# A change to a kernel

A Trainium2 kernel in raw Bass for eight cores. Each change is traced through the code before it is run; then its result is given, and at the end why.

## The inputs

From the reference program:

~~~python
kernel_name = 'mk_prb_d1_jaxref_4096_d99dc6'
def setup_inputs(seed: int = 0):
    np.random.seed(seed)
    _w = jnp.asarray
    def _L0_attn_setup():
        import jax, jax.numpy as jnp
        import numpy as np
        import math
        NUM_HEADS = 32
        HEAD_DIM = 128
        HIDDEN = NUM_HEADS * HEAD_DIM
        BATCH = 2
        SEQ = 2048
        def _alibi_slopes(n_heads):
            closest_pow2 = 2 ** math.floor(math.log2(n_heads))
            base = 2.0 ** (-2.0 ** (-(math.log2(closest_pow2) - 3)))
            slopes = [base ** i for i in range(1, closest_pow2 + 1)]
            if closest_pow2 != n_heads:
                extra_base = 2.0 ** (-2.0 ** (-(math.log2(2 * closest_pow2) - 3)))
                n_extra = min(closest_pow2, n_heads - closest_pow2)
                slopes += [extra_base ** i for i in range(1, 2 * n_extra + 1, 2)]
            return jnp.asarray(slopes, dtype=jnp.float32)
        key = jax.random.key(seed)
        k1, k2, k3, k4 = jax.random.split(key, 4)
        hidden_states = jax.random.normal(k1, (BATCH, SEQ, HIDDEN), dtype=jnp.float32)
        Wq = jax.random.normal(k2, (HIDDEN, HIDDEN), dtype=jnp.float32) * 0.02
        Wkv = jax.random.normal(k3, (HIDDEN, 2 * HEAD_DIM), dtype=jnp.float32) * 0.02
        Wo = jax.random.normal(k4, (HIDDEN, HIDDEN), dtype=jnp.float32) * 0.02
        return {'hidden_states': hidden_states, 'Wq': Wq, 'Wkv': Wkv, 'Wo': Wo}
    _L0_attn_in = _L0_attn_setup()
    def _L0_ffn_setup():
        import jax, jax.numpy as jnp
        import numpy as np
        BLOCK = 32
        key = jax.random.key(seed)
        k1, k2, k3 = jax.random.split(key, 3)
        B, S, I, O = (2, 2048, 4096, 4096)
        A = jax.random.normal(k1, (B, S, I), dtype=jnp.float32)
        w_q = jax.random.randint(k2, (O, I), 0, 255, dtype=jnp.int32)
        scales = jax.random.uniform(k3, (O, I // BLOCK), dtype=jnp.float32) * 0.05
        return {'A': A, 'w_q': w_q, 'scales': scales}
    _L0_ffn_in = _L0_ffn_setup()
    _d = {
        "L0_attn_hidden_states": _L0_attn_in["hidden_states"],
        "L0_attn_Wq": _L0_attn_in["Wq"],
        "L0_attn_Wkv": _L0_attn_in["Wkv"],
        "L0_attn_Wo": _L0_attn_in["Wo"],
        "L0_ffn_w_q": _L0_ffn_in["w_q"],
        "L0_ffn_scales": _L0_ffn_in["scales"],
    }
    _x0 = _d["L0_attn_hidden_states"]
    _d["L0_attn_hidden_states"] = jax.random.normal(jax.random.fold_in(jax.random.key(seed), 1), (4, 2048, 4096), dtype=_x0.dtype)
    del _x0
    return _d
~~~

## The kernel

This version passes the check below.

~~~python
import math
from contextlib import ExitStack
import numpy as np
import ml_dtypes
import concourse.bass as bass
import concourse.mybir as mybir
from concourse.bass_utils import run_bass_kernel_spmd
F32 = mybir.dt.float32
BF16 = mybir.dt.bfloat16
I32 = mybir.dt.int32
AF = mybir.ActivationFunctionType
ALU = mybir.AluOpType
B, S, D = 4, 2048, 4096
NH, HD = 32, 128
NT = 16
NOB = D // 128
ATT_SCALE = 1.0 / math.sqrt(HD)
BIG = 3.0e38
def _alibi_slopes(n_heads):
    cp2 = 2 ** math.floor(math.log2(n_heads))
    base = 2.0 ** (-2.0 ** (-(math.log2(cp2) - 3)))
    slopes = [base ** i for i in range(1, cp2 + 1)]
    if cp2 != n_heads:
        eb = 2.0 ** (-2.0 ** (-(math.log2(2 * cp2) - 3)))
        ne = min(cp2, n_heads - cp2)
        slopes += [eb ** i for i in range(1, 2 * ne + 1, 2)]
    return slopes
SLOPES = [float(s) for s in _alibi_slopes(NH)]
def pos_of(j):
    return 3 - j if j < 4 else j
def j_at(p):
    return 3 - p if p < 4 else p
def key_slot(t):
    return 2 * j_at(t) if t < 8 else 2 * (t - 8) + 1
def load_blocks(half):
    return [2 * j_at(p) + half for p in range(8)] + [2 * i + 1 - half for i in range(8)]
ORDER = [7, 0, 6, 1, 5, 2, 4, 3]
ITEMS = [(h, j) for h in range(NH) for j in ORDER]
NI = len(ITEMS)
LAG = 4
NORM = 2
def chunks_of(j):
    n = 256 * (j + 1)
    return [(0, n)] if n <= 1024 else [(0, 1024), (1024, n)]
def groups_of(j):
    n = 2 * j + 2
    return [(0, n)] if n <= 8 else [(0, n // 2), (n // 2, n)]
CH0, GR0 = [0], [0]
for _h, _j in ITEMS:
    CH0.append(CH0[-1] + len(chunks_of(_j)))
    GR0.append(GR0[-1] + len(groups_of(_j)))
NCH, NGR = CH0[NI], GR0[NI]
Q_FILL = {4: [(0, 0)], 6: [(1, 0)], 8: [(0, 1)], 9: [(1, 1)], 10: [(2, 0)], 11: [(2, 1)],
          12: [(3, 0)], 13: [(3, 1)], 15: [(4, 0)], 16: [(4, 1)]}
NH1 = 5
QG = []
for _t in range(NT + 1):
    QG += Q_FILL.get(_t, [])
NQ1 = len(QG)
QG += [(h, qc) for h in range(NH1, NH) for qc in range(2)]
QIDX = {g: i for i, g in enumerate(QG)}
PAIR = 9
QSTEPS = (len(QG) - NQ1) // 2 * PAIR
def q_done(h):
    return max(QIDX[(h, 0)], QIDX[(h, 1)]) + 1
def q_upto(g):
    if g < 0:
        return 0
    p, r = g // PAIR, g % PAIR + 1
    return min((len(QG) - NQ1) * 32, 64 * p + (r * 8 if r <= 4 else 32 + (r - 4) * 32 // 5))
FF0 = QSTEPS + 4
NSTEP = NI + LAG + 1
def f_upto(g):
    if g < NI:
        return max(0, (g + 1 - FF0) * 32 // (NI - FF0))
    return 32 + (g + 1 - NI) * 32 // (NSTEP - NI)
def build_rel(half):
    out = np.zeros((128, 2048), dtype=np.float64)
    qi = np.arange(128)[:, None]
    for s in range(16):
        off = (s // 2 * 2 + half if s % 2 == 0 else s // 2 * 2 + 1 - half) * 128
        k = off + np.arange(128)[None, :] - (14 + half) * 128 - qi
        out[:, s * 128:(s + 1) * 128] = np.where(k <= 0, k, -1e30)
    return out.astype(np.float32)
BASE = 16512
O_XNT = BASE
O_QAT = O_XNT + 65536
O_KT = O_QAT + 65536
O_VT = O_KT + 4096
O_WQ = O_VT + 4096
O_R = O_WQ + 16384
O_SB = O_R + 8192
O_PB = O_SB + 12288
O_PT = O_PB + 12288
O_SM = O_PT + 18432
def build_nc():
    nc = bass.Bass("TRN2", target_bir_lowering=False)
    x_d = nc.dram_tensor("x", [S, D], F32, kind="ExternalInput").ap()
    xT_d = nc.dram_tensor("xT", [D, 1024], F32, kind="ExternalInput").ap()
    wq_d = nc.dram_tensor("wq", [NH, 128, 32 * 128], F32, kind="ExternalInput").ap()
    wkv_d = nc.dram_tensor("wkv", [128, 32 * 256], F32, kind="ExternalInput").ap()
    wo_d = nc.dram_tensor("wo", [NOB, 128, 32 * 128], F32, kind="ExternalInput").ap()
    wqi_d = nc.dram_tensor("wqi", [NOB, 128, 32 * 128], I32, kind="ExternalInput").ap()
    scales_d = nc.dram_tensor("scales", [128, D], F32, kind="ExternalInput").ap()
    ident_d = nc.dram_tensor("ident", [128, 128], F32, kind="ExternalInput").ap()
    rel_d = nc.dram_tensor("rel", [128, 2048], F32, kind="ExternalInput").ap()
    out_d = nc.dram_tensor("out", [D, 1024], F32, kind="ExternalOutput").ap()
    at = nc.alloc_sbuf_tensor_at
    xnt = at("xnt", [128, 32 * 1024], BF16, offset=O_XNT)
    qat = at("qat", [128, NH * 1024], BF16, offset=O_QAT)
    kt = at("kt", [128, 2048], BF16, offset=O_KT)
    vt = at("vt", [128, 2048], BF16, offset=O_VT)
    wqs = at("wqs", [128, 2 * D], BF16, offset=O_WQ)
    xblk = at("xblk", [128, 3 * D], F32, offset=O_QAT + 8 * 2048)
    xn_tm = at("xn_tm", [128, 2 * D], BF16, offset=O_R)
    wkvb = at("wkvb", [128, 32 * 256], BF16, offset=O_R + 16384)
    xnto = at("xnto", [128, 2 * D], BF16, offset=O_R + 32768)
    knat = at("knat", [128, 2 * 128], BF16, offset=O_R + 49152)
    rel = at("rel_s", [128, 2048], F32, offset=O_R)
    sb = at("sb", [128, 3072], F32, offset=O_SB)
    pb = at("pb", [128, 2 * 2048 + 2 * 1024], BF16, offset=O_PB)
    pt = at("pt", [128, 18 * 512], BF16, offset=O_PT)
    wit = [at("wit0", [128, D], BF16, offset=O_WQ), at("wit1", [128, D], BF16, offset=O_R),
           at("wit2", [128, D], BF16, offset=O_PB)]
    wot = [at("wot0", [128, D], BF16, offset=O_WQ + 8192), at("wot1", [128, D], BF16, offset=O_SB),
           at("wot2", [128, D], BF16, offset=O_PT), at("wot3", [128, D], BF16, offset=O_PT + 8192)]
    xo = [at("xo0", [128, 1024], F32, offset=O_SB + 8192), at("xo1", [128, 1024], F32, offset=O_PB + 8192),
          at("xo2", [128, 1024], F32, offset=O_KT)]
    ident = at("ident_s", [128, 128], BF16, offset=O_SM)
    sct = at("sct", [128, 3 * 128], F32, offset=O_SM + 256)
    lnst = at("lnst", [128, 2 * 48], F32, offset=O_SM + 1792)
    lnag = at("lnag", [128, 2 * 2], F32, offset=O_SM + 2176)
    lnmv = at("lnmv", [128, 2 * 4], F32, offset=O_SM + 2208)
    mx = at("mx", [128, 4 * 2], F32, offset=O_SM + 2240)
    sm = at("sm", [128, 4], F32, offset=O_SM + 2272)
    rc = at("rc", [128, 4], F32, offset=O_SM + 2304)
    with ExitStack() as stk:
        sem = lambda name: stk.enter_context(nc.semaphore(name))
        ld = [sem(f"ld{i}") for i in range(3)]
        ident_ld = sem("ident_ld")
        wkv_ld = sem("wkv_ld")
        rel_ld = sem("rel_ld")
        sc_ld = [sem(f"sc_ld{i}") for i in range(3)]
        wq_ld = [sem(f"wq_ld{i}") for i in range(2)]
        wo_ld = [sem(f"wo_ld{i}") for i in range(4)]
        wi_ld = [sem(f"wi_ld{i}") for i in range(3)]
        xt_ld = [sem(f"xt_ld{i}") for i in range(3)]
        so = [sem(f"so{i}") for i in range(3)]
        ln_step = sem("ln_step")
        ln_var = sem("ln_var")
        ln_std = sem("ln_std")
        ln_ok = sem("ln_ok")
        xn_ok = sem("xn_ok")
        tr_ok = sem("tr_ok")
        xe_ok = sem("xe_ok")
        kv_ok = sem("kv_ok")
        ke_ok = sem("ke_ok")
        kt_ok = sem("kt_ok")
        kte_ok = sem("kte_ok")
        q_ok = sem("q_ok")
        qa_ok = sem("qa_ok")
        qv_ok = sem("qv_ok")
        sc_ok = sem("sc_ok")
        mx_ok = sem("mx_ok")
        ex_ok = sem("ex_ok")
        rc_ok = sem("rc_ok")
        pn_ok = sem("pn_ok")
        pt_ok = sem("pt_ok")
        pe_ok = sem("pe_ok")
        av_ok = sem("av_ok")
        ao_ok = sem("ao_ok")
        d0_ok = sem("d0_ok")
        dq_ok = sem("dq_ok")
        of_ok = sem("of_ok")
        oo_ok = sem("oo_ok")
        cmb_ok = sem("cmb_ok")
        st1 = ExitStack()
        en = st1.enter_context
        psKV = en(nc.psum_tensor("psKV", [128, 1024], F32))
        psKT = en(nc.psum_tensor("psKT", [128, 1024], BF16))
        en(nc.psum_tensor("ps_pad", [128, 512], F32))
        psT = en(nc.psum_tensor("psT", [128, 2048], BF16))
        psV = en(nc.psum_tensor("psV", [128, 512], F32))
        psQ = en(nc.psum_tensor("psQ", [128, 512], F32))
        st1.close()
        st2 = ExitStack()
        psS = st2.enter_context(nc.psum_tensor("psS", [128, 2048], F32))
        st2.close()
        st3 = ExitStack()
        psE = st3.enter_context(nc.psum_tensor("psE", [128, 4096], F32))
        st3.close()
        def q_bank(i):
            return psV if i < NQ1 and i % 2 == 1 else psQ
        def p_slice(g, n):
            p0 = g // 2 % 2 * 2048 if g % 2 == 0 else 4096 + g // 2 % 2 * 1024
            return pb[:, p0:p0 + n]
        def s_slice(g, a, b):
            s0 = 0 if g % 2 == 0 else 2048
            return sb[:, s0 + a:s0 + b]
        def e_bank(ob, half):
            bank = ((7, 1), (2, 3))[ob % 2][half]
            return psE[:, bank * 512:(bank + 1) * 512]
        def sync_program(e):
            for t in range(NT):
                if t >= 3:
                    e.wait_ge(xn_ok, t - 2)
                s = 2 - t % 3
                e.dma_start(out=xblk[:, s * D:(s + 1) * D], in_=x_d[t * 128:(t + 1) * 128, :]).then_inc(ld[t % 3], 16)
            for ob in range(3):
                e.dma_start(out=sct[:, ob * 128:(ob + 1) * 128],
                            in_=scales_d[:, ob * 128:(ob + 1) * 128]).then_inc(sc_ld[ob], 16)
            e.wait_ge(tr_ok, 4 * 15)
            e.dma_start(out=rel[:], in_=rel_d).then_inc(rel_ld, 16)
            for ob in range(NOB + 1):
                if ob < NOB:
                    if ob >= 3:
                        e.wait_ge(so[ob % 3], 16 * (ob // 3))
                    if ob == 0:
                        e.wait_ge(ex_ok, NI)
                    if ob == 1:
                        e.wait_ge(pt_ok, NGR)
                    if ob == 2:
                        e.wait_ge(sc_ok, NCH)
                    e.dma_start(out=xo[ob % 3][:], in_=xT_d[ob * 128:(ob + 1) * 128, :]).then_inc(xt_ld[ob % 3], 16)
                    if ob + 3 < NOB:
                        if ob == 0:
                            e.wait_ge(d0_ok, 4)
                        else:
                            e.wait_ge(dq_ok, ob)
                        e.dma_start(out=sct[:, (ob % 3) * 128:(ob % 3 + 1) * 128],
                                    in_=scales_d[:, (ob + 3) * 128:(ob + 4) * 128]).then_inc(sc_ld[ob % 3], 16)
                if ob >= 1:
                    o = ob - 1
                    e.wait_ge(cmb_ok, 2 * (o + 1))
                    e.dma_start(out=out_d[o * 128:(o + 1) * 128, :], in_=xo[o % 3][:]).then_inc(so[o % 3], 16)
            for i in range(3):
                e.wait_ge(so[i], 16 * ((NOB - i + 2) // 3))
        def gpsimd_program(e):
            e.dma_start(out=ident[:], in_=ident_d).then_inc(ident_ld, 16)
            e.wait_ge(ld[0], 16)
            e.dma_start(out=wkvb[:], in_=wkv_d).then_inc(wkv_ld, 16)
            e.wait_ge(ld[2], 16)
            for h in range(NH):
                if h >= 2:
                    e.wait_ge(q_ok, q_done(h - 2))
                e.dma_start(out=wqs[:, (h % 2) * D:(h % 2 + 1) * D], in_=wq_d[h]).then_inc(wq_ld[h % 2], 16)
            e.wait_ge(q_ok, q_done(NH - 2))
            e.dma_start(out=wit[0][:], in_=wqi_d[0]).then_inc(wi_ld[0], 16)
            e.wait_ge(q_ok, q_done(NH - 1))
            e.dma_start(out=wot[0][:], in_=wo_d[0]).then_inc(wo_ld[0], 16)
            e.wait_ge(mx_ok, NCH)
            e.dma_start(out=wit[1][:], in_=wqi_d[1]).then_inc(wi_ld[1], 16)
            e.wait_ge(ex_ok, NI)
            e.dma_start(out=wot[1][:], in_=wo_d[1]).then_inc(wo_ld[1], 16)
            e.wait_ge(pt_ok, NGR)
            e.dma_start(out=wit[2][:], in_=wqi_d[2]).then_inc(wi_ld[2], 16)
            e.wait_ge(av_ok, 2 * NH)
            for ob in range(2, 4):
                e.dma_start(out=wot[ob][:], in_=wo_d[ob]).then_inc(wo_ld[ob], 16)
            for ob in range(3, NOB):
                e.wait_ge(of_ok, ob - 2)
                e.dma_start(out=wit[ob % 3][:], in_=wqi_d[ob]).then_inc(wi_ld[ob % 3], 16)
                if ob + 1 < NOB:
                    e.wait_ge(oo_ok, ob - 2)
                    e.dma_start(out=wot[(ob + 1) % 4][:], in_=wo_d[ob + 1]).then_inc(wo_ld[(ob + 1) % 4], 16)
        def vector_program(e):
            def ln_stats(t):
                s, b2 = 2 - t % 3, t % 2
                e.wait_ge(ld[t % 3], 16 * (t // 3 + 1))
                for c in range(8):
                    ins = e.bn_stats(lnst[:, b2 * 48 + c * 6:b2 * 48 + (c + 1) * 6],
                                     xblk[:, s * D + c * 512:s * D + (c + 1) * 512])
                ins.then_inc(ln_step, 1)
                e.wait_ge(ln_step, 3 * t + 1)
                if t >= 2:
                    e.wait_ge(xn_ok, t - 1)
                e.bn_aggr(lnag[:, b2 * 2:(b2 + 1) * 2], lnst[:, b2 * 48:(b2 + 1) * 48]).then_inc(ln_step, 1)
                e.wait_ge(ln_step, 3 * t + 2)
                e.tensor_scalar(lnmv[:, b2 * 4:b2 * 4 + 1], lnag[:, b2 * 2 + 1:b2 * 2 + 2],
                                1e-5, None, ALU.add).then_inc(ln_var, 1)
                e.wait_ge(ln_std, t + 1)
                e.reciprocal(lnmv[:, b2 * 4 + 2:b2 * 4 + 3], lnmv[:, b2 * 4 + 1:b2 * 4 + 2]).then_inc(ln_step, 1)
                e.wait_ge(ln_step, 3 * t + 3)
                e.scalar_tensor_tensor(lnmv[:, b2 * 4 + 3:b2 * 4 + 4], lnag[:, b2 * 2:b2 * 2 + 1], -1.0,
                                       lnmv[:, b2 * 4 + 2:b2 * 4 + 3], ALU.mult, ALU.mult).then_inc(ln_ok, 1)
            def kv_evict(t):
                e.wait_ge(kv_ok, t + 1)
                if t >= 2:
                    e.wait_ge(kt_ok, t - 1)
                k0 = t % 2 * 512
                s = key_slot(t)
                e.tensor_copy(knat[:, t % 2 * 128:(t % 2 + 1) * 128], psKV[:, k0:k0 + 128])
                e.tensor_copy(vt[:, s * 128:(s + 1) * 128], psKV[:, k0 + 128:k0 + 256]).then_inc(ke_ok, 1)
            def kt_evict(t):
                s = key_slot(t)
                e.wait_ge(kt_ok, t + 1)
                e.tensor_copy(kt[:, s * 128:(s + 1) * 128], psKT[:, t % 2 * 128:(t % 2 + 1) * 128]).then_inc(kte_ok, 1)
            ln_stats(0)
            for t in range(NT + 1):
                if t + 1 < NT:
                    ln_stats(t + 1)
                if t >= 2:
                    kt_evict(t - 2)
                if t >= 1:
                    kv_evict(t - 1)
            kt_evict(NT - 1)
            def q_evict(i):
                h, qc = QG[i]
                e.wait_ge(q_ok, i + 1)
                e.tensor_scalar(qat[:, h * 1024 + qc * 512:h * 1024 + (qc + 1) * 512], psQ[:],
                                ATT_SCALE / SLOPES[h], None, ALU.mult).then_inc(qv_ok, 1)
            def row_min(g, k):
                h, j = ITEMS[g]
                c = CH0[g] + k
                a, b = chunks_of(j)[k]
                n = 256 * (j + 1)
                e.wait_ge(sc_ok, c + 1)
                if k == 0 and g >= 2:
                    e.wait_ge(ex_ok, g - 1)
                if c == 0:
                    e.wait_ge(rel_ld, 16)
                if k == 1:
                    e.wait_ge(mx_ok, c)
                prev = BIG if k == 0 else mx[:, g % 4 * 2:g % 4 * 2 + 1]
                e.tensor_tensor_reduce(s_slice(g, a, b), psS[:, c % 2 * 1024:c % 2 * 1024 + b - a],
                                       rel[:, 2048 - n + a:2048 - n + b], -SLOPES[h], prev, ALU.add, ALU.min,
                                       mx[:, g % 4 * 2 + k:g % 4 * 2 + k + 1]).then_inc(mx_ok, 1)
            def row_reciprocal(g):
                e.wait_ge(ex_ok, g + 1)
                e.reciprocal(rc[:, g % 4:g % 4 + 1], sm[:, g % 4:g % 4 + 1]).then_inc(rc_ok, 1)
            def normalise(g):
                n = 256 * (ITEMS[g][1] + 1)
                e.wait_ge(rc_ok, g + 1)
                e.tensor_scalar(p_slice(g, n), p_slice(g, n), rc[:, g % 4:g % 4 + 1], None,
                                ALU.mult).then_inc(pn_ok, 1)
            def av_evict(i):
                h, lo = i // 2, i % 2
                q0 = h * 1024 + (0 if lo else 512)
                e.wait_ge(av_ok, i + 1)
                e.tensor_copy(qat[:, q0:q0 + 512], psV[:]).then_inc(ao_ok, 1)
            def dequant_part(k):
                e.wait_ge(wi_ld[0], 16)
                e.wait_ge(sc_ld[0], 16)
                w = wit[0][:, k * 1024:(k + 1) * 1024].rearrange("p (t c) -> p t c", c=128)
                sc = bass.AP(sct, 0, [[3 * 128, 128], [0, 8], [1, 128]])
                e.scalar_tensor_tensor(w, w, 128.0, sc, ALU.subtract, ALU.mult).then_inc(d0_ok, 1)
            for g in range(NSTEP):
                for i in range(NQ1, len(QG)):
                    if q_upto(g - 2) < (i - NQ1 + 1) * 32 <= q_upto(g - 1):
                        q_evict(i)
                if g < NI:
                    row_min(g, 0)
                if NORM <= g < NI + NORM:
                    row_reciprocal(g - NORM)
                if g < NI and len(chunks_of(ITEMS[g][1])) == 2:
                    row_min(g, 1)
                if NORM <= g < NI + NORM:
                    normalise(g - NORM)
                if g >= 8 and g % 8 == LAG - 1:
                    av_evict(2 * (g // 8 - 1))
                if g >= 8 and g % 8 == LAG:
                    av_evict(2 * (g // 8 - 1) + 1)
                if QSTEPS <= g < QSTEPS + 4:
                    dequant_part(g - QSTEPS)
            def dequant(ob):
                b3 = ob % 3
                e.wait_ge(wi_ld[b3], 16 * (ob // 3 + 1))
                e.wait_ge(sc_ld[b3], 16 * (ob // 3 + 1))
                w = wit[b3][:].rearrange("p (t c) -> p t c", c=128)
                sc = bass.AP(sct, b3 * 128, [[3 * 128, 128], [0, 32], [1, 128]])
                e.scalar_tensor_tensor(w, w, 128.0, sc, ALU.subtract, ALU.mult).then_inc(dq_ok, 1)
            def combine(ob, half):
                xt = xo[ob % 3][:, half * 512:(half + 1) * 512]
                if ob == 0:
                    e.wait_ge(oo_ok, 1)
                else:
                    e.wait_ge(of_ok, ob + 1)
                e.wait_ge(xt_ld[ob % 3], 16 * (ob // 3 + 1))
                e.tensor_tensor(xt, e_bank(ob, half), xt, ALU.add).then_inc(cmb_ok, 1)
            dequant(1)
            for ob in range(NOB):
                if ob + 2 < NOB:
                    dequant(ob + 2)
                combine(ob, 0)
                combine(ob, 1)
        def scalar_program(e):
            def std(t):
                b2 = t % 2
                e.wait_ge(ln_var, t + 1)
                e.activation(lnmv[:, b2 * 4 + 1:b2 * 4 + 2], lnmv[:, b2 * 4:b2 * 4 + 1], AF.Sqrt).then_inc(ln_std, 1)
            def normed(t):
                s, b2 = 2 - t % 3, t % 2
                e.wait_ge(ln_ok, t + 1)
                if t >= 2:
                    e.wait_ge(tr_ok, 4 * (t - 1))
                e.activation(xn_tm[:, b2 * D:(b2 + 1) * D], xblk[:, s * D:(s + 1) * D], AF.Identity,
                             bias=lnmv[:, b2 * 4 + 3:b2 * 4 + 4], scale=lnmv[:, b2 * 4 + 2:b2 * 4 + 3]
                             ).then_inc(xn_ok, 1)
            def q_evict(h, qc):
                i = QIDX[(h, qc)]
                e.wait_ge(q_ok, i + 1)
                e.mul(qat[:, h * 1024 + qc * 512:h * 1024 + (qc + 1) * 512], q_bank(i)[:],
                      ATT_SCALE / SLOPES[h]).then_inc(qa_ok, 1)
            std(0)
            normed(0)
            for t in range(NT + 1):
                if t < NT:
                    if t >= 10:
                        e.wait_ge(kv_ok, t - 1)
                    for gr in range(4):
                        if gr == 3 and t + 1 < NT:
                            std(t + 1)
                        e.wait_ge(tr_ok, t * 4 + gr + 1)
                        if t < 8:
                            dst = bass.AP(xnt, (gr * 8) * 1024 + t * 128, [[32 * 1024, 128], [1024, 8], [1, 128]])
                        else:
                            dst = bass.AP(xnto, t % 2 * D + gr * 1024, [[2 * D, 128], [128, 8], [1, 128]])
                        e.copy(dst, psT[:, gr % 2 * 1024:(gr % 2 + 1) * 1024].rearrange("p (i c) -> p i c", c=128)
                               ).then_inc(xe_ok, 1)
                    if t + 1 < NT:
                        normed(t + 1)
                for h, qc in Q_FILL.get(t, []):
                    q_evict(h, qc)
            def exps(g):
                h, j = ITEMS[g]
                n = 256 * (j + 1)
                k = len(chunks_of(j)) - 1
                e.wait_ge(mx_ok, CH0[g + 1])
                if g >= 4:
                    e.wait_ge(pt_ok, GR0[g - 3])
                e.activation(p_slice(g, n), s_slice(g, 0, n), AF.Exp, bias=mx[:, g % 4 * 2 + k:g % 4 * 2 + k + 1],
                             scale=-1.0, accum_out=sm[:, g % 4:g % 4 + 1]).then_inc(ex_ok, 1)
            def pt_evict(g, k):
                h, j = ITEMS[g]
                i = GR0[g] + k
                a, b = groups_of(j)[k]
                e.wait_ge(pt_ok, i + 1)
                if k == 0 and g % 8 < 2 and h >= 1:
                    e.wait_ge(av_ok, 2 * (h - 1) + 1 + g % 8)
                c0 = a * 512 + (j - 4) * 128 if j >= 4 else (18 - b) * 512 + (3 - j) * 128
                e.copy(bass.AP(pt, c0, [[18 * 512, 128], [512, b - a], [1, 128]]),
                       psT[:, i % 2 * 1024:i % 2 * 1024 + (b - a) * 128].rearrange("p (i c) -> p i c", c=128)
                       ).then_inc(pe_ok, 1)
            for g in range(NI + LAG):
                if g >= LAG:
                    for k in range(len(groups_of(ITEMS[g - LAG][1]))):
                        pt_evict(g - LAG, k)
                if g < NI:
                    exps(g)
        def tensor_program(e):
            def q_matmul(i, dt):
                h, qc = QG[i]
                if dt == 0:
                    e.wait_ge(wq_ld[h % 2], 16 * (h // 2 + 1))
                    if NQ1 > i >= 2:
                        e.wait_ge(qa_ok, i - 1)
                    if i >= NQ1:
                        e.wait_ge(qa_ok, NQ1)
                    if i > NQ1:
                        e.wait_ge(qv_ok, i - NQ1)
                w0 = h % 2 * D + dt * 128
                ins = e.matmul(q_bank(i)[:], wqs[:, w0:w0 + 128],
                               xnt[:, dt * 1024 + qc * 512:dt * 1024 + (qc + 1) * 512],
                               start=(dt == 0), stop=(dt == 31))
                if dt == 31:
                    ins.then_inc(q_ok, 1)
            def x_transposes(t, gr):
                gid = t * 4 + gr
                if gr == 0:
                    e.wait_ge(xn_ok, t + 1)
                if gid == 0:
                    e.wait_ge(ident_ld, 16)
                if gid >= 2:
                    e.wait_ge(xe_ok, gid - 1)
                for i in range(8):
                    x0 = t % 2 * D + (gr * 8 + i) * 128
                    ins = e.transpose(psT[:, gid % 2 * 1024 + i * 128:gid % 2 * 1024 + (i + 1) * 128],
                                      xn_tm[:, x0:x0 + 128], ident[:])
                ins.then_inc(tr_ok, 1)
            def k_transpose(t):
                e.wait_ge(ke_ok, t + 1)
                if t >= 2:
                    e.wait_ge(kte_ok, t - 1)
                e.transpose(psKT[:, t % 2 * 128:(t % 2 + 1) * 128], knat[:, t % 2 * 128:(t % 2 + 1) * 128],
                            ident[:]).then_inc(kt_ok, 1)
            def kv_product(t, d0, d1):
                if d0 == 0:
                    e.wait_ge(xe_ok, 4 * (t + 1))
                    if t == 0:
                        e.wait_ge(wkv_ld, 16)
                    if t >= 2:
                        e.wait_ge(ke_ok, t - 1)
                for dt in range(d0, d1):
                    if t < 8:
                        lhsT = xnt[:, dt * 1024 + t * 128:dt * 1024 + (t + 1) * 128]
                    else:
                        lhsT = xnto[:, t % 2 * D + dt * 128:t % 2 * D + (dt + 1) * 128]
                    ins = e.matmul(psKV[:, t % 2 * 512:t % 2 * 512 + 256], lhsT, wkvb[:, dt * 256:(dt + 1) * 256],
                                   start=(dt == 0), stop=(dt == 31))
                if d1 == 32:
                    ins.then_inc(kv_ok, 1)
            for t in range(NT + 1):
                if t < NT:
                    x_transposes(t, 0)
                    x_transposes(t, 1)
                if t >= 2:
                    k_transpose(t - 2)
                if t >= 1:
                    kv_product(t - 1, 0, 10)
                if t < NT:
                    x_transposes(t, 2)
                if t >= 1:
                    kv_product(t - 1, 10, 20)
                if t < NT:
                    x_transposes(t, 3)
                if t >= 1:
                    kv_product(t - 1, 20, 32)
                for h, qc in Q_FILL.get(t, []):
                    for dt in range(32):
                        if t == NT and dt == 20:
                            k_transpose(NT - 1)
                        q_matmul(QIDX[(h, qc)], dt)
            def scores(g):
                h, j = ITEMS[g]
                p0 = h * 1024 + pos_of(j) * 128
                if g % 8 == 0 and h < NH1:
                    e.wait_ge(qa_ok, q_done(h))
                if g % 8 == 0 and h >= NH1:
                    e.wait_ge(qv_ok, q_done(h) - NQ1)
                if g == 0:
                    e.wait_ge(kte_ok, NT)
                for k, (a, b) in enumerate(chunks_of(j)):
                    c = CH0[g] + k
                    if c >= 2:
                        e.wait_ge(mx_ok, c - 1)
                    for k0 in range(a, b, 512):
                        k1 = min(b, k0 + 512)
                        ins = e.matmul(psS[:, c % 2 * 1024 + k0 - a:c % 2 * 1024 + k1 - a], qat[:, p0:p0 + 128],
                                       kt[:, k0:k1], start=True, stop=True)
                    ins.then_inc(sc_ok, 1)
            def p_transposes(g):
                h, j = ITEMS[g]
                n = 256 * (j + 1)
                e.wait_ge(pn_ok, g + 1)
                for k, (a, b) in enumerate(groups_of(j)):
                    gid = GR0[g] + k
                    if gid >= 2:
                        e.wait_ge(pe_ok, gid - 1)
                    for i in range(b - a):
                        kb = a + i if j >= 4 else b - 1 - i
                        ins = e.transpose(psT[:, gid % 2 * 1024 + i * 128:gid % 2 * 1024 + (i + 1) * 128],
                                          p_slice(g, n)[:, kb * 128:(kb + 1) * 128], ident[:])
                    ins.then_inc(pt_ok, 1)
            def by_v(i):
                h, lo = i // 2, i % 2
                e.wait_ge(pe_ok, GR0[8 * h + 7 + lo])
                if i >= 1:
                    e.wait_ge(ao_ok, i)
                nkb = 8 if lo else 16
                for kb in range(nkb):
                    if lo:
                        w = (4 - kb // 2) * 128
                        rhs, o0 = pt[:, (17 - kb) * 512:(17 - kb) * 512 + w], 0
                    else:
                        o0 = max(0, kb // 2 - 4) * 128
                        rhs, w = pt[:, kb * 512 + o0:(kb + 1) * 512], 512 - o0
                    ins = e.matmul(psV[:, o0:o0 + w], vt[:, kb * 128:(kb + 1) * 128], rhs,
                                   start=(kb == 0), stop=(kb == nkb - 1))
                ins.then_inc(av_ok, 1)
            def f_matmul(ob, dt, half, first, final):
                return e.matmul(e_bank(ob, half), wit[ob % 3][:, dt * 128:(dt + 1) * 128],
                                xnt[:, dt * 1024 + half * 512:dt * 1024 + (half + 1) * 512], start=first, stop=final)
            for g in range(NSTEP):
                if g < NI:
                    scores(g)
                if g >= 8 and g % 8 == LAG - 1:
                    by_v(2 * (g // 8 - 1))
                if g >= 8 and g % 8 == LAG:
                    by_v(2 * (g // 8 - 1) + 1)
                if LAG <= g < NI + LAG:
                    p_transposes(g - LAG)
                for m in range(q_upto(g - 1) if g else 0, q_upto(g)):
                    q_matmul(NQ1 + m // 32, m % 32)
                for m in range(f_upto(g - 1), f_upto(g)):
                    if m == 0:
                        e.wait_ge(d0_ok, 4)
                        e.wait_ge(qv_ok, len(QG) - NQ1)
                    if m == 32:
                        e.wait_ge(mx_ok, NCH)
                    ins = f_matmul(0, m % 32, m // 32, m % 32 == 0, False)
                    if m == 63:
                        ins.then_inc(of_ok, 1)
            for ob in range(NOB):
                e.wait_ge(wo_ld[ob % 4], 16 * (ob // 4 + 1))
                if ob == 0:
                    e.wait_ge(ao_ok, 2 * NH)
                if ob == 1:
                    e.wait_ge(mx_ok, NCH)
                if ob >= 2:
                    e.wait_ge(cmb_ok, 2 * (ob - 1))
                for h in range(NH):
                    for half in range(2):
                        ins = e.matmul(e_bank(ob, half), wot[ob % 4][:, h * 128:(h + 1) * 128],
                                       qat[:, h * 1024 + half * 512:h * 1024 + (half + 1) * 512],
                                       start=(ob > 0 and h == 0), stop=(ob == 0 and h == NH - 1))
                ins.then_inc(oo_ok, 1)
                if ob == 0:
                    continue
                e.wait_ge(dq_ok, ob)
                for dt in range(32):
                    for half in range(2):
                        ins = f_matmul(ob, dt, half, False, dt == 31)
                ins.then_inc(of_ok, 1)
        with nc.Block() as block:
            block.sync(sync_program)
            block.gpsimd(gpsimd_program)
            block.vector(vector_program)
            block.scalar(scalar_program)
            block.tensor(tensor_program)
    mybir.codegen_inst_isa_subclasses(nc)
    return nc
def _feature_order():
    return np.arange(D).reshape(128, 32).T.reshape(-1)
def _tiled(w, cols):
    runs = w.shape[1] // cols
    return np.ascontiguousarray(w.reshape(128, 32, runs, cols).transpose(2, 0, 1, 3)).reshape(runs, 128, 32 * cols)
def kernel(L0_attn_hidden_states, L0_attn_Wq, L0_attn_Wkv, L0_attn_Wo,
           L0_ffn_w_q, L0_ffn_scales):
    x = np.asarray(L0_attn_hidden_states, dtype=np.float32)
    wq = _tiled(np.asarray(L0_attn_Wq, dtype=np.float32), 128)
    wkv = _tiled(np.asarray(L0_attn_Wkv, dtype=np.float32), 256)[0]
    wo = np.asarray(L0_attn_Wo, dtype=np.float32)
    wo = np.ascontiguousarray(wo.reshape(NH, 128, NOB, 128).transpose(2, 1, 0, 3)).reshape(NOB, 128, NH * 128)
    wqi = _tiled(np.asarray(L0_ffn_w_q, dtype=np.int32).T, 128)
    scales = np.ascontiguousarray(np.asarray(L0_ffn_scales, dtype=np.float32).T)
    nc = build_nc()
    in_maps = []
    for c in range(8):
        b, half = c // 2, c % 2
        perm = np.concatenate([np.arange(t * 128, (t + 1) * 128) for t in load_blocks(half)])
        in_maps.append({
            "x": np.ascontiguousarray(x[b][perm][:, _feature_order()]),
            "xT": np.ascontiguousarray(x[b][perm[:1024]].T),
            "wq": wq, "wkv": wkv, "wo": wo, "wqi": wqi, "scales": scales,
            "ident": np.eye(128, dtype=np.float32),
            "rel": build_rel(half),
        })
    res = run_bass_kernel_spmd(nc, in_maps, core_ids=list(range(8)))
    out = np.empty((B, S, D), dtype=np.float32)
    for c in range(8):
        b, half = c // 2, c % 2
        oc = np.asarray(res.results[c]["out"], dtype=np.float32)
        for i, t in enumerate(load_blocks(half)[:8]):
            out[b, t * 128:(t + 1) * 128, :] = oc[:, i * 128:(i + 1) * 128].T
    return out
~~~

## The check

Each version is built for the chip and then run in the instruction-level simulator with its race detector on. The run must end, and the outputs must be finite and agree with the reference within bounds. A version can fail by a data race, a semaphore race, a deadlock, NaN or inf, wrong values, a read of memory that it has not written, or a refusal by the build. The simulator fills memory that was never written with NaN and refuses most reads of bytes that still belong to an earlier tile.

## Change 1, to the kernel above

~~~diff
--- before.py
+++ after.py
@@ -50,8 +50,8 @@
     CH0.append(CH0[-1] + len(chunks_of(_j)))
     GR0.append(GR0[-1] + len(groups_of(_j)))
 NCH, NGR = CH0[NI], GR0[NI]
-Q_FILL = {4: [(0, 0)], 6: [(1, 0)], 8: [(0, 1)], 9: [(1, 1)], 10: [(2, 0)], 11: [(2, 1)],
-          12: [(3, 0)], 13: [(3, 1)], 15: [(4, 0)], 16: [(4, 1)]}
+Q_FILL = {4: [(0, 0)], 5: [(1, 0)], 8: [(0, 1)], 9: [(1, 1)], 10: [(2, 0)], 11: [(2, 1)],
+          12: [(3, 0)], 13: [(3, 1)], 14: [(4, 0)], 16: [(4, 1)]}
 NH1 = 5
 QG = []
 for _t in range(NT + 1):
@@ -61,6 +61,8 @@
 QIDX = {g: i for i, g in enumerate(QG)}
 PAIR = 9
 QSTEPS = (len(QG) - NQ1) // 2 * PAIR
+def q_tile(h):
+    return max(t for t in Q_FILL for f, _ in Q_FILL[t] if f == h)
 def q_done(h):
     return max(QIDX[(h, 0)], QIDX[(h, 1)]) + 1
 def q_upto(g):
@@ -237,13 +239,31 @@
                 e.wait_ge(so[i], 16 * ((NOB - i + 2) // 3))
         def gpsimd_program(e):
             e.dma_start(out=ident[:], in_=ident_d).then_inc(ident_ld, 16)
-            e.wait_ge(ld[0], 16)
-            e.dma_start(out=wkvb[:], in_=wkv_d).then_inc(wkv_ld, 16)
-            e.wait_ge(ld[2], 16)
-            for h in range(NH):
+            def wq_load(h):
                 if h >= 2:
                     e.wait_ge(q_ok, q_done(h - 2))
                 e.dma_start(out=wqs[:, (h % 2) * D:(h % 2 + 1) * D], in_=wq_d[h]).then_inc(wq_ld[h % 2], 16)
+            def normed(t):
+                s, b2 = 2 - t % 3, t % 2
+                e.wait_ge(ln_ok, t + 1)
+                if t >= 2:
+                    e.wait_ge(tr_ok, 4 * (t - 1))
+                e.tensor_scalar(xn_tm[:, b2 * D:(b2 + 1) * D], xblk[:, s * D:(s + 1) * D],
+                                lnmv[:, b2 * 4 + 2:b2 * 4 + 3], lnmv[:, b2 * 4 + 3:b2 * 4 + 4], ALU.mult, ALU.add
+                                ).then_inc(xn_ok, 1)
+            e.wait_ge(ld[0], 16)
+            e.dma_start(out=wkvb[:], in_=wkv_d).then_inc(wkv_ld, 16)
+            for t in range(NT):
+                normed(t)
+                if t == 2:
+                    wq_load(0)
+                    wq_load(1)
+                for h in range(2, NH1 + 2):
+                    if q_tile(h - 2) + 1 == t:
+                        wq_load(h)
+            for h in range(2, NH):
+                if h >= NH1 + 2 or q_tile(h - 2) + 1 >= NT:
+                    wq_load(h)
             e.wait_ge(q_ok, q_done(NH - 2))
             e.dma_start(out=wit[0][:], in_=wqi_d[0]).then_inc(wi_ld[0], 16)
             e.wait_ge(q_ok, q_done(NH - 1))
@@ -388,28 +408,17 @@
                 b2 = t % 2
                 e.wait_ge(ln_var, t + 1)
                 e.activation(lnmv[:, b2 * 4 + 1:b2 * 4 + 2], lnmv[:, b2 * 4:b2 * 4 + 1], AF.Sqrt).then_inc(ln_std, 1)
-            def normed(t):
-                s, b2 = 2 - t % 3, t % 2
-                e.wait_ge(ln_ok, t + 1)
-                if t >= 2:
-                    e.wait_ge(tr_ok, 4 * (t - 1))
-                e.activation(xn_tm[:, b2 * D:(b2 + 1) * D], xblk[:, s * D:(s + 1) * D], AF.Identity,
-                             bias=lnmv[:, b2 * 4 + 3:b2 * 4 + 4], scale=lnmv[:, b2 * 4 + 2:b2 * 4 + 3]
-                             ).then_inc(xn_ok, 1)
             def q_evict(h, qc):
                 i = QIDX[(h, qc)]
                 e.wait_ge(q_ok, i + 1)
                 e.mul(qat[:, h * 1024 + qc * 512:h * 1024 + (qc + 1) * 512], q_bank(i)[:],
                       ATT_SCALE / SLOPES[h]).then_inc(qa_ok, 1)
             std(0)
-            normed(0)
             for t in range(NT + 1):
                 if t < NT:
                     if t >= 10:
                         e.wait_ge(kv_ok, t - 1)
                     for gr in range(4):
-                        if gr == 3 and t + 1 < NT:
-                            std(t + 1)
                         e.wait_ge(tr_ok, t * 4 + gr + 1)
                         if t < 8:
                             dst = bass.AP(xnt, (gr * 8) * 1024 + t * 128, [[32 * 1024, 128], [1024, 8], [1, 128]])
@@ -417,8 +426,6 @@
                             dst = bass.AP(xnto, t % 2 * D + gr * 1024, [[2 * D, 128], [128, 8], [1, 128]])
                         e.copy(dst, psT[:, gr % 2 * 1024:(gr % 2 + 1) * 1024].rearrange("p (i c) -> p i c", c=128)
                                ).then_inc(xe_ok, 1)
-                    if t + 1 < NT:
-                        normed(t + 1)
                 for h, qc in Q_FILL.get(t, []):
                     q_evict(h, qc)
             def exps(g):
~~~

### Trace

1. The hunks in order.
 - `Q_FILL`: group (1,0) moves from slot 6 to 5, and (4,0) from 15 to 14. It touches QG order, psQ/psV, qat, `q_ok`, `qa_ok`.
 - `q_tile(h)`: new helper, the last tile slot that holds a Q group of head h.
 - gpsimd_program: `wq_load` becomes a function. `normed(t)` arrives as a GpSimd `tensor_scalar` (reads xblk, lnmv; writes xn_tm; increments `xn_ok`). The loop over 16 tiles interleaves wq loads. `e.wait_ge(ld[2], 16)` goes.
 - scalar_program, first part: `normed` and `normed(0)` go; `if gr == 3 and t + 1 < NT: std(t + 1)` goes.
 - scalar_program, second part: `normed(t + 1)` goes.

2. `Q_FILL`. Over t = 0..16, QG begins (0,0), (1,0), (0,1), (1,1), (2,0), (2,1), (3,0), (3,1), (4,0), (4,1). That is the old order, so NQ1 = 10 and QIDX are unchanged, and `q_bank` alternates as before. Does (1,0) at slot 5 read unwritten xnt? qc = 0 reads columns 0..511 of each dt, tiles 0 to 3. At slot 5 the tensor queue has already passed `e.wait_ge(xe_ok, 4 * (t + 1))` for tile 4, which is 20 evictions. Closed. Group (4,0) at slot 14 has xnt complete, since only tiles below 8 go there. qat of head 4 occupies bytes 8192 to 10239, below xblk's start at 8*2048 = 16384. Closed.

3. `q_tile` and the load loop. q_tile gives 8, 9, 11, 13, 16 for heads 0 to 4. In the tile loop heads 0 and 1 load after t = 2; head 2 at t = 9, 3 at 10, 4 at 12, 5 at 14. Head 6 needs 17, so it is taken in the last loop through `q_tile(h - 2) + 1 >= NT`. For h ≥ 7, `h >= NH1 + 2` short-circuits, so `max` never sees an empty sequence. Each head loads once, in ascending order, so `wq_ld[h % 2]` thresholds hold. Would the wait inside the load at t = 9 block what it waits for? Head 2 waits `q_ok >= q_done(0)` = 3, met by (0,1) in tensor slot 8, which needs normed(0..8), all issued already. No cycle there. The last head of the loop, 5 at t = 14, waits on q_done(3) = 8, produced in slot 13. No cycle either.

4. Operand legality of the new `tensor_scalar`. Output xn_tm is bf16 in SBUF, [128, 4096]; input xblk is F32 in SBUF; both scalars are [128,1] F32 slices of lnmv; ops are mult then add, in the argument order the vector calls use. GpSimd touches no PSUM here, which is the engine's forbidden memory by the Trainium skill's page on PSUM. (x * rstd) + (-mean * rstd) equals what the activation computed. The Trainium skill does not list every GpSimd instruction, but nothing in the operands conflicts with what it says.

5. Ordering around the moved `normed`. For t = 0: `e.wait_ge(ln_ok, t + 1)` waits for the vector's last small operation, which itself waited `ln_step >= 3` for the reciprocal, and before that waited for `ld`. So lnmv columns 2 and 3 and xblk are visible. For t ≥ 2 `tr_ok >= 4*(t-1)` protects xn_tm's half. xblk's reload waits `xn_ok >= t - 2`, now incremented by GpSimd. The lnst/lnag reuse in ln_stats waits `xn_ok >= t - 1`. Each core of GpSimd reads only data that VectorE and DMA wrote, so the cross-core warning about consecutive Pool instructions has no pair here.

6. The dropped `ld[2]` wait. wqs lies at O_WQ, 8192*2 bytes long, disjoint from xblk, and in the new code loads come after normed(2), whose `ln_ok >= 3` implies ld[2] has reached 16 anyway. Closed.

7. The removed ScalarE lines and their waits. `normed(t + 1)` was replaced on GpSimd. What replaced `std(t + 1)`? The function `std` remains:
 `e.wait_ge(ln_var, t + 1)` then the Sqrt activation `.then_inc(ln_std, 1)`.
 After the change its calls are: `std(0)` before the loop. Within the loop, the gr body is now `e.wait_ge(tr_ok, ...)`, the dst choice, and `e.copy`. Following the gr loop comes only the Q_FILL loop. `exps` and `pt_evict` do not call it, and no other program increments `ln_std`. Could a context line outside the hunks hold a call? The second hunk counts 28 old lines against 17 new: eight for the function `normed`, one for `normed(0)`, two for the std pair, eleven removed, none added. The third is 8 against 6, none added. The vector program lies in no hunk. So the maximum of `ln_std` is 1.

8. Running by hand. Vector: `ln_stats(0)` does bn_stats, bn_aggr, the add of 1e-5 (`ln_var` = 1), waits `ln_std >= 1`. ScalarE's std(0) gives 1. The reciprocal and the final operation follow; `ln_ok` = 1. Then the loop's t = 0 calls `ln_stats(1)`: ld[1] ≥ 16 comes; bn_stats; `ln_step >= 4`; bn_aggr; `ln_step >= 5`; the add makes `ln_var` = 2; then `e.wait_ge(ln_std, t + 1)` with t = 1 needs 2. `ln_std` stays at 1.

9. The other engines at that point.
 - GpSimd: normed(0) done, `xn_ok` = 1; normed(1) waits `ln_ok >= 2`, which is only incremented after the vector's blocked wait.
 - TensorE: x_transposes(0, 0..3) complete with `tr_ok` = 4; x_transposes(1, 0) waits `xn_ok >= 2`.
 - ScalarE: four copies, `xe_ok` = 4, then t = 1 waits `tr_ok >= 5`.
 - SP: block 3 goes out at `xn_ok >= 1`; block 4 waits `xn_ok >= 2`.
 Every engine then waits on another, and no queue holds an instruction able to raise `ln_std`. The stop holds on every schedule, since no timing alters a count of 1 against a threshold of 2.

10. Anything failing before that? Up to the stop the accesses include: three x loads plus a fourth into the slot that normed(0) released through `xn_ok`; ident and wkvb loads into disjoint bytes (wkvb at O_R + 16384, ending at O_R + 32768, where xnto starts); the first four transpose groups alternating psT halves, each after `xe_ok >= gid - 1`; std(0) writing lnmv column 1, waited by `ln_std`. No unordered pair shows, and the values are finite. No wq load is issued yet, because that needs normed(2).

11. Weighing. The Q reorder, the load schedule and the moved normalise close. The one fault is the removed `std(t + 1)`, whose wait in `ln_stats` stayed behind; it is certain and is met at the second x block, before any output is written. Forecast: the run stops with VectorE waiting on `ln_std >= 2` for ever, a deadlock.

Verdict before the run: it deadlocks (chance of passing: 2 in 100).

### Result

The version deadlocked.

~~~text
DeadlockException: Deadlock detected!
simulate(): machine quiescent with 5 timeline(s) still parked — deadlock:
  Core 0: DVE is stuck at I-573 (EventSemaphore, just before kernel.py:302): ln_std (Sem126) is 1 and must be >= 2. Everything found on this core that adds to it has run; ACT I-3634 (Activation, kernel.py:410) is the last in program order.
  Core 0: SP is stuck at I-83 (EventSemaphore, just before kernel.py:210): xn_ok (Sem128) is 1 and must be >= 2. PL I-309 (TensorScalarPtr, kernel.py:251) would add 1, but comes 1 instruction after I-308, where PL is stuck; 14 more instructions would add to it.
  Core 0: PL is stuck at I-308 (EventSemaphore, just before kernel.py:251): ln_ok (Sem127) is 1 and must be >= 2. DVE I-576 (TensorScalarPtr, kernel.py:304) would add 1, but comes 3 instructions after I-573, where DVE is stuck; 14 more instructions would add to it.
  Core 0: PE is stuck at I-5421 (EventSemaphore, just before kernel.py:484): xn_ok (Sem128) is 1 and must be >= 2. PL I-309 (TensorScalarPtr, kernel.py:251) would add 1, but comes 1 instruction after I-308, where PL is stuck; 14 more instructions would add to it.
  Core 0: ACT is stuck at I-3643 (EventSemaphore, just before kernel.py:427): tr_ok (Sem129) is 4 and must be >= 5. PE I-5430 (Matmult, kernel.py:484) would add 1, but comes 9 instructions after I-5421, where PE is stuck; 59 more instructions would add to it.
~~~

## Trying a fix

Steps 7 and 8 found this fault: `std(0)` is the only remaining ScalarE increment of `ln_std`, so DVE at I-573 reads 1 against 2 in `ln_stats(1)`. The removed `std(t + 1)` must return on ScalarE; the normalise stays on GpSimd.

~~~diff
--- before.py
+++ after.py
@@ -420,4 +420,6 @@
                         e.wait_ge(kv_ok, t - 1)
                     for gr in range(4):
+                        if gr == 3 and t + 1 < NT:
+                            std(t + 1)
                         e.wait_ge(tr_ok, t * 4 + gr + 1)
                         if t < 8:
~~~

The restored calls raise `ln_std` to 16, matching all 16 calls of `ln_stats`. Before `ln_var` reaches t + 2, VectorE needs `xn_ok >= t` and earlier evictions, none of which needs the copy behind `std(t + 1)`. The `lnmv` halves are reused only after `xn_ok` counts their GpSimd reader. The loads of heads 2 to 5 wait for slots 8, 9, 11 and 13, whose blocks are already normalised. What remains is a possible fault hidden in the later, previously unreached part. Chance of passing: 93 in 100.

The patched version passed the check.

The pass bears out that the missing `std` calls were the fault, and that no second fault lay behind them in the simulator (not run on a chip). The patch cures it without extra order: the old line returns as the ScalarE half of a handshake VectorE still uses, and the fourth copy again queues behind the square root. By the code, the start of the `gr` loop would serve too.

## Why change 1 failed

The deciding rule comes from the code and the message: a wait needs its count to be reached, and no order of events can replace a missing increment. Before the change `std(0)` and the call at `gr == 3` gave one square root for each of the 16 blocks. A chip would hang too (not run); the Trainium skill's page on debugging hangs names unsatisfiable semaphore waits as a usual cause.

The trace in hindsight. The forecast was right, by the real cause. Steps 7 and 8 decided it, and the parked values of steps 8 (VectorE) and 9 (the other four) agree with the message.

Step 7, "The second hunk counts 28 old lines against 17 new": that is the fourth hunk of the diff; the second has 6 old and 8 new. Its "The third is 8 against 6" is the fifth; the third has 13 and 31.

Step 10, "each after `xe_ok >= gid - 1`": the wait stands under `if gid >= 2`, so groups 0 and 1 have none; groups 2 and 3 wait for 1 and 2.

Step 5, "The lnst/lnag reuse in ln_stats waits `xn_ok >= t - 1`": that wait stands after the `bn_stats` calls and before `bn_aggr`, so it covers lnag and lnmv only. lnst is rewritten before it, and is kept safe by VectorE's own `e.wait_ge(ln_step, 3 * t + 2)` after the earlier `bn_aggr`.

The patched version passes with the GpSimd `tensor_scalar`, the Q reorder and the interleaved weight loads unchanged, which agrees with the conclusions of steps 2 to 6 in the simulator.

To carry over. When a stage moves to another engine and its old lines are deleted, count for each semaphore of the chain the increments left against the highest threshold still waited for. Check especially a helper call that was removed beside the moved one but not recreated anywhere.
